# Narrower windows for the first edge pass, in three stretches of the sorted edge list

A Trainium2 kernel in raw Bass, reviewed for correctness before it was run.

## The reference

~~~python
import numpy as np
import jax
import jax.numpy as jnp
def _softmax(x, axis=-1):
    return jax.nn.softmax(x, axis=axis)
def _gelu(x):
    return jax.nn.gelu(x, approximate=True)
def _silu(x):
    return jax.nn.silu(x)
def _sigmoid(x):
    return jax.nn.sigmoid(x)
def _layernorm(x, axis=-1, eps=1e-05):
    m = jnp.mean(x, axis=axis, keepdims=True)
    v = jnp.var(x, axis=axis, keepdims=True)
    return (x - m) / jnp.sqrt(v + eps)
def _scatter_add(tgt, idx, src, axis=0):
    return tgt.at[idx].add(src)
def _segment_sum(src, seg, n):
    return jax.ops.segment_sum(src, seg, n)
kernel_name = 'mk_gnn_preln_d2_gnn_r8_b36beb'
def setup_inputs(seed: int=0):
    np.random.seed(seed)
    _w = jnp.asarray
    def _rec_inputs():
        import jax
        import jax.numpy as jnp
        _gk = jax.random.key(seed)
        x = -0.000202 + 1 * jax.random.normal(jax.random.fold_in(_gk, 1), (12500, 64), jnp.float32)
        src = jax.random.randint(jax.random.fold_in(_gk, 2), (400000,), 0, 12500, jnp.int32)
        dst = jnp.minimum((12500 * jax.random.uniform(jax.random.fold_in(_gk, 3), (400000,)) ** 2.0).astype(jnp.int32), 99999)
        _o = jnp.argsort(dst, stable=True)
        src = src[_o]
        dst = dst[_o]
        edge_attr_64 = 5.93493e-05 + 1.00006 * jax.random.normal(jax.random.fold_in(_gk, 11), (400000, 64), jnp.float32)
        return (x, src, dst, edge_attr_64)
    x, src, dst, edge_attr_64 = _rec_inputs()
    def _L0_gnn_setup():
        import jax, jax.numpy as jnp
        import numpy as np
        N_NODES = 12500
        N_EDGES = 150000
        D_NODE = 64
        D_EDGE = 64
        HIDDEN = 128
        EPS = 1e-05
        def _layer_norm(h, g, b):
            mu = jnp.mean(h, axis=-1, keepdims=True)
            var = jnp.mean(jnp.square(h - mu), axis=-1, keepdims=True)
            return (h - mu) * jax.lax.rsqrt(var + EPS) * g + b
        key = jax.random.key(seed)
        ks = jax.random.split(key, 10)
        d_in = D_NODE + D_EDGE
        s0 = 1.0 / np.sqrt(d_in)
        s1 = 1.0 / np.sqrt(HIDDEN)
        return {'x': jax.random.normal(ks[0], (N_NODES, D_NODE), dtype=jnp.float32), 'edge_index': jax.random.randint(ks[1], (2, N_EDGES), 0, N_NODES, dtype=jnp.int64), 'edge_attr': jax.random.normal(ks[2], (N_EDGES, D_EDGE), dtype=jnp.float32), 'W0': jax.random.uniform(ks[3], (d_in, HIDDEN), jnp.float32, -s0, s0), 'b0': jnp.zeros((HIDDEN,), jnp.float32), 'W1': jax.random.uniform(ks[4], (HIDDEN, HIDDEN), jnp.float32, -s1, s1), 'b1': jnp.zeros((HIDDEN,), jnp.float32), 'W2': jax.random.uniform(ks[5], (HIDDEN, D_NODE), jnp.float32, -s1, s1), 'b2': jnp.zeros((D_NODE,), jnp.float32), 'ln_g': jnp.ones((D_NODE,), jnp.float32), 'ln_b': jnp.zeros((D_NODE,), jnp.float32)}
    _L0_gnn_all = _L0_gnn_setup()
    _L0_gnn_in = {k: v for k, v in _L0_gnn_all.items() if k in ('W0', 'b0', 'W1', 'b1', 'W2', 'b2', 'ln_g', 'ln_b')}
    del _L0_gnn_all
    def _L1_gnn_setup():
        import jax, jax.numpy as jnp
        import numpy as np
        N_NODES = 12500
        N_EDGES = 125000
        D = 64
        def _glorot(key, shape):
            lim = 1.0 / np.sqrt(shape[0])
            return jax.random.uniform(key, shape, dtype=jnp.float32, minval=-lim, maxval=lim)
        def _sage_conv(h, src, dst, deg_inv, Wl, bl, Wr):
            agg = jax.ops.segment_sum(h[src], dst, num_segments=h.shape[0]) * deg_inv
            return agg @ Wl + bl + h @ Wr
        key = jax.random.key(seed)
        ks = jax.random.split(key, 12)
        x = jax.random.normal(ks[0], (N_NODES, D), dtype=jnp.float32)
        edge_index = jax.random.randint(ks[1], (2, N_EDGES), 0, N_NODES, dtype=jnp.int64)
        inp = {'x': x, 'edge_index': edge_index}
        names = ['W1l', 'b1', 'W1r', 'W2l', 'b2', 'W2r', 'W3l', 'b3', 'W3r']
        k = 2
        for i in range(3):
            inp[names[3 * i]] = _glorot(ks[k], (D, D))
            k += 1
            inp[names[3 * i + 1]] = jnp.zeros((D,), dtype=jnp.float32)
            inp[names[3 * i + 2]] = _glorot(ks[k], (D, D))
            k += 1
        return inp
    _L1_gnn_all = _L1_gnn_setup()
    _L1_gnn_in = {k: v for k, v in _L1_gnn_all.items() if k in ('W1l', 'b1', 'W1r', 'W2l', 'b2', 'W2r', 'W3l', 'b3', 'W3r')}
    del _L1_gnn_all
    return {'x': x, 'src': src, 'dst': dst, 'edge_attr_64': edge_attr_64, 'L0_gnn_W0': _L0_gnn_in['W0'], 'L0_gnn_b0': _L0_gnn_in['b0'], 'L0_gnn_W1': _L0_gnn_in['W1'], 'L0_gnn_b1': _L0_gnn_in['b1'], 'L0_gnn_W2': _L0_gnn_in['W2'], 'L0_gnn_b2': _L0_gnn_in['b2'], 'L0_gnn_ln_g': _L0_gnn_in['ln_g'], 'L0_gnn_ln_b': _L0_gnn_in['ln_b'], 'L1_gnn_W1l': _L1_gnn_in['W1l'], 'L1_gnn_b1': _L1_gnn_in['b1'], 'L1_gnn_W1r': _L1_gnn_in['W1r'], 'L1_gnn_W2l': _L1_gnn_in['W2l'], 'L1_gnn_b2': _L1_gnn_in['b2'], 'L1_gnn_W2r': _L1_gnn_in['W2r'], 'L1_gnn_W3l': _L1_gnn_in['W3l'], 'L1_gnn_b3': _L1_gnn_in['b3'], 'L1_gnn_W3r': _L1_gnn_in['W3r']}
def reference(x, src, dst, edge_attr_64, L0_gnn_W0, L0_gnn_b0, L0_gnn_W1, L0_gnn_b1, L0_gnn_W2, L0_gnn_b2, L0_gnn_ln_g, L0_gnn_ln_b, L1_gnn_W1l, L1_gnn_b1, L1_gnn_W1r, L1_gnn_W2l, L1_gnn_b2, L1_gnn_W2r, L1_gnn_W3l, L1_gnn_b3, L1_gnn_W3r):
    import jax
    import jax.numpy as jnp
    def _L0_gnn_ref(x, edge_index, edge_attr, W0, b0, W1, b1, W2, b2, ln_g, ln_b):
        import jax, jax.numpy as jnp
        import numpy as np
        N_NODES = 12500
        N_EDGES = 150000
        D_NODE = 64
        D_EDGE = 64
        HIDDEN = 128
        EPS = 1e-05
        def _layer_norm(h, g, b):
            mu = jnp.mean(h, axis=-1, keepdims=True)
            var = jnp.mean(jnp.square(h - mu), axis=-1, keepdims=True)
            return (h - mu) * jax.lax.rsqrt(var + EPS) * g + b
        col = edge_index[1]
        agg = jax.ops.segment_sum(edge_attr, col, num_segments=N_NODES)
        h = jnp.concatenate([x, agg], axis=-1)
        h = jax.nn.relu(h @ W0 + b0)
        h = jax.nn.relu(h @ W1 + b1)
        h = h @ W2 + b2
        h = _layer_norm(h, ln_g, ln_b)
        return h + x
    def _L1_gnn_ref(x, edge_index, W1l, b1, W1r, W2l, b2, W2r, W3l, b3, W3r):
        import jax, jax.numpy as jnp
        import numpy as np
        N_NODES = 12500
        N_EDGES = 125000
        D = 64
        def _glorot(key, shape):
            lim = 1.0 / np.sqrt(shape[0])
            return jax.random.uniform(key, shape, dtype=jnp.float32, minval=-lim, maxval=lim)
        def _sage_conv(h, src, dst, deg_inv, Wl, bl, Wr):
            agg = jax.ops.segment_sum(h[src], dst, num_segments=h.shape[0]) * deg_inv
            return agg @ Wl + bl + h @ Wr
        src, dst = (edge_index[0], edge_index[1])
        n = x.shape[0]
        deg = jax.ops.segment_sum(jnp.ones((src.shape[0],), dtype=x.dtype), dst, num_segments=n)
        deg_inv = (1.0 / jnp.maximum(deg, 1.0))[:, None]
        h = jax.nn.relu(_sage_conv(x, src, dst, deg_inv, W1l, b1, W1r))
        h = jax.nn.relu(_sage_conv(h, src, dst, deg_inv, W2l, b2, W2r))
        return _sage_conv(h, src, dst, deg_inv, W3l, b3, W3r)
    edge_index = jnp.stack([src, dst])
    h = jnp.maximum(_layernorm(x, axis=-1), 0.0)
    x = x + _L0_gnn_ref(h, edge_index, edge_attr_64, L0_gnn_W0, L0_gnn_b0, L0_gnn_W1, L0_gnn_b1, L0_gnn_W2, L0_gnn_b2, L0_gnn_ln_g, L0_gnn_ln_b)
    h = jnp.maximum(_layernorm(x, axis=-1), 0.0)
    x = x + _L1_gnn_ref(h, edge_index, L1_gnn_W1l, L1_gnn_b1, L1_gnn_W1r, L1_gnn_W2l, L1_gnn_b2, L1_gnn_W2r, L1_gnn_W3l, L1_gnn_b3, L1_gnn_W3r)
    return x
_drawn_inputs = setup_inputs
def setup_inputs(seed=0):
    import zlib
    import numpy as np
    out = dict(_drawn_inputs(seed))
    spreads = {'L0_gnn_b0': (0.0, 0.322),
     'L0_gnn_b1': (0.0, 0.1),
     'L0_gnn_b2': (0.0, 0.1),
     'L0_gnn_ln_g': (1.0, 0.2),
     'L0_gnn_ln_b': (0.0, 0.1),
     'L1_gnn_b1': (0.0, 0.785),
     'L1_gnn_b2': (0.0, 0.291),
     'L1_gnn_b3': (0.0, 0.1)}
    factors = {}
    for name, (base, spread) in spreads.items():
        noise = np.random.default_rng([zlib.crc32(name.encode()), seed]).standard_normal(out[name].shape)
        drawn = base * np.exp(spread * noise) if base else spread * noise
        out[name] = jnp.asarray(drawn.astype(out[name].dtype))
    for name, factor in factors.items():
        out[name] = (out[name] * factor).astype(out[name].dtype)
    return out
~~~

## The kernel before

This version passed the check below.

Parts that the change does not touch are left out, as marked.

~~~python
from contextlib import ExitStack
from math import ceil, sqrt
import numpy as np
import concourse.bass as bass
from concourse import mybir
F32 = mybir.dt.float32
BF16 = mybir.dt.bfloat16
F16 = mybir.dt.float16
I32 = mybir.dt.int32
U8 = mybir.dt.uint8
ALU = mybir.AluOpType
ACT = mybir.ActivationFunctionType
AX = mybir.AxisListType.X
P = 128
D = 64
HID = 128
EPS = 1e-5
T = 5
GE = T * P
BG = 5
RING = 5
BODY = 25
WIN = 64
OH_SLOTS = 5
LAG = 2
CP, J = 125, 4
CH = CP * J
COLS = 128
GSLOT = 4
MAX_BLOCKS = 82
ROUND = 12582912.0
class Region:
    def __init__(self, k, w, units, first_tile, first_block, first_unit, first_quantum, first_base):
        self.k, self.w, self.units, self.pairs = k, w, units, 0
        self.first_tile, self.first_block, self.first_unit = first_tile, first_block, first_unit
# ... lines 36 to 41 left out
    blocks = property(lambda self: 2 * self.pairs)
def plan(n_nodes, n_edges):
    n_tiles = n_edges // P
    regions, t, b, u, q, s = [], 0, 0, 0, 0, 0
# ... lines 46 to 55 left out
                break
        if (n_tiles - end) / T < 2 * (b + 2) + 6 or b + 4 > MAX_BLOCKS:
            units = max(x for x in range(units) if (n_tiles - t - 2 * x * k) % T == 0
                        and (n_tiles - t - 2 * x * k) / T >= (2 * (b + 2) + 3 if x else 2 * b + 3))
            if units:
                regions.append(Region(k, w, units, t, b, u, q, s))
                regions[-1].pairs = 1
            return regions
        if not regions or (regions[-1].k, regions[-1].w) != (k, w):
            regions.append(Region(k, w, units, t, b, u, q, s))
        r = regions[-1]
        r.pairs += 1
        t, b, u = end, b + 2, u + 2 * units
        q += 2 * units * len(r.quanta)
        s += 2 * r.padded
def gnn_kernel(nc, x, src, dst, edge_attr, W0, b0, W1, b1, W2, b2, ln_g, ln_b,
               W1l, c1, W1r, W2l, c2, W2r, W3l, c3, W3r, out):
    N = x.shape[0]
    E = src.shape[0]
    NT = E // P
    NG = E // GE
    Q = max(q for q in range(1, P + 1) if NG % q == 0)
    S = NG // Q
    TR = S * T
    NC = N // CH
    NR = NC * J
    NIT = NG // BODY
    NWIN = -(-N // WIN)
    WIDE = (NWIN + COLS // WIN) * WIN
    RE = TR * P
    regions = plan(N, E)
    last = regions[-1]
    TD = last.first_tile + last.tiles
    NB = last.first_block + last.blocks
    NU = last.first_unit + last.blocks * last.units
    NQ = last.first_quantum + last.blocks * last.units * len(last.quanta)
    NBASE = last.first_base + last.blocks * last.padded
    G = (NT - TD) // T
    BBASE = NBASE + 4 * ceil(G / 4)
    ALL_BASES = BBASE + NB
    PAIRED = 2 * NB
    REST4 = (G - PAIRED - 3) // 4
    REST = PAIRED + 4 * REST4
    WMAX = max(r.w for r in regions)
    KW = max(r.k * r.w for r in regions)
    KMAX = max(r.k for r in regions)
    assert N % CH == 0 and E % GE == 0 and NG % BODY == 0 and (NT - TD) % T == 0 and G >= PAIRED + 3
    assert WMAX * NR <= 2048 and KMAX * P <= 256 and 2 * (NU + G + NG + NB) <= NR * D
    OHB = KW * NR + KMAX * P
    slot_uses = [len(range(s, G, GSLOT)) for s in range(GSLOT)]
    with ExitStack() as ctx:
        def sb(name, shape, dt=F32):
            return ctx.enter_context(nc.sbuf_tensor(name, shape, dt))
        def sem(name):
            return ctx.enter_context(nc.semaphore(name))
        agg_h = sb("agg_h", [P, max(WIDE, 3 * RE, NR * D)])
        NRD = NR * D
        CB = COLS * NR // 2
# ... lines 114 to 169 left out
        QUARTER = COLS // 4
        QB = QUARTER * NR // 4
# ... lines 172 to 174 left out
        psum = ctx.enter_context(nc.psum_tensor("psum", [P, 8, 512], F32))
        ps = [psum[:, i, :] for i in range(8)]
        PROD, TURN, WBANK = 4, 5, 6
        tile_dram = nc.dram_tensor("tile_dram", [3, NT], F32).ap()
        base_dram = nc.dram_tensor("base_dram", [ALL_BASES], I32).ap()
        deg_dram = nc.dram_tensor("deg_dram", [N], F32).ap()
        dinv_dram = nc.dram_tensor("dinv_dram", [N], F32).ap()
        resid_dram = nc.dram_tensor("resid_dram", [CP, NRD], F32).ap()
        tables = [nc.dram_tensor(f"h_table{i}", [N, D], F32).ap() for i in range(3)]
        x1_dram = nc.dram_tensor("x1_dram", [N, D], F32).ap()
        count_dram = nc.dram_tensor("count_dram", [NB, CP, COLS * NR], U8).ap()
# ... lines 186 to 283 left out
        N_W = 18
# ... lines 285 to 311 left out
        def load_attr(sp, s, group, landed):
            sp.dma_start(ring[:, s, :], attr_v[bass.ds(group, 1)].rearrange("o p r -> (o p) r")).then_inc(landed, 16)
        def store_out(sp, k):
            n = 2 * NC + k
# ... lines 316 to 323 left out
        def to_bf16(eng, layer, b, c, q):
            eng.wait_ge(s_quarter[q], b * 16 + ((layer - 1) * NB + 1) * 16)
            eng.wait_ge(s_mul, b + (layer * NB + 1))
            copy, done = (nc.scalar.copy, s_cva) if q == 3 else (nc.vector.tensor_copy, s_cvd)
            copy(counts[c][:, q * QUARTER:(q + 1) * QUARTER, :], quarter[q].rearrange("p (d a) -> p d a", a=NR)).then_inc(done, 1)
        def next_block(r, b):
            n = b + (r.first_block + 1)
            return None if isinstance(n, int) and n == NB else n
        def copy_h(act, n):
            for k in range(NC):
                act.wait_ge(s_ht, n * NC + k + 1)
                nc.scalar.copy(agg_h[D:2 * D, cidx(k)].rearrange("f (p j) -> f j p", j=J),
                               ps[4 + k % 2][0:D, 0:CH].rearrange("f (j p) -> f j p", j=J)).then_inc(s_hc, 1)
        def transpose_h(pe, n):
            pe.wait_ge(s_h, n + 1)
            for k in range(NC):
                if k >= 2:
                    pe.wait_ge(s_hc, n * NC + k - 1)
                for j in range(J):
                    r = k * J + j
                    mm = nc.tensor.transpose(ps[4 + k % 2][0:D, j * CP:(j + 1) * CP], hrows[:, r * D:(r + 1) * D],
                                             ident[0:CP, 0:CP])
                mm.then_inc(s_ht, 1)
        def after_conv(dve, layer, k, output_rows, own):
            if layer == 2:
# ... lines 349 to 379 left out
        def _(sp):
# ... lines 381 to 430 left out
            sp.wait_ge(s_pass, 1)
            sp.dma_start(deg_dram.rearrange("(o n) -> o n", o=1), deg[:, 0:N]).then_inc(s_deg_st, 16)
            sp.wait_ge(s_bases_st, 16)
            sp.dma_start(bases[:, 0:ALL_BASES], base_dram.rearrange("(o n) -> o n", o=1)).then_inc(s_bases_ld, 16)
            sp.wait_ge(s_deg_st, 16)
            sp.dma_start(degs[0:CP, :], deg_dram.rearrange("(p c) -> p c", p=CP)).then_inc(s_deg_ld, 16)
# ... lines 437 to 491 left out
            for b in range(2):
                sp.wait_ge(s_store[b], 16 * len([n for n in range(3 * NC) if n % 2 == b]))
        @block.gpsimd
        def _(pool):
            nc.gpsimd.memset(ident[:], 0.0).then_inc(s_const, 1)
            nc.gpsimd.iota(iota[:], pattern=[[1, WIN]], base=0, channel_multiplier=0,
                           allow_small_or_imprecise_dtypes=True).then_inc(s_const, 1)
            nc.gpsimd.iota(iota16[:], pattern=[[1, max(P, WMAX * NR)]], base=0, channel_multiplier=0,
                           allow_small_or_imprecise_dtypes=True).then_inc(s_const, 1)
            nc.gpsimd.memset(ones[:], 1.0).then_inc(s_const, 1)
            nc.gpsimd.memset(ones16[:], 1.0).then_inc(s_const, 1)
            nc.gpsimd.memset(eps[:], EPS).then_inc(s_const, 1)
            pool.wait_ge(s_const, 6)
# ... lines 505 to 507 left out
            pool.wait_ge(s_w, 16 * N_W)
            nc.gpsimd.tensor_tensor(xrows, xrows, hrows, ALU.add).then_inc(s_resid, 1)
            pool.wait_ge(s_resid, 1)
            nc.gpsimd.tensor_tensor(rows3(xrows), rows3(xrows), feat(2), ALU.add).then_inc(s_resid, 1)
            pool.wait_ge(s_sq_in, 3)
            nc.gpsimd.tensor_tensor(rows3(yrows), rows3(yrows), feat(3), ALU.add).then_inc(s_x1, 1)
            pool.wait_ge(s_flag, 1)
            covered = pool.value_load(flag[0:1, 0:1], min_val=0, max_val=1)
            for layer in range(3):
                if layer == 0:
                    pool.wait_ge(s_tab, 16)
                else:
                    for b in range(2):
                        pool.wait_ge(s_store[b], 16 * len([n for n in range(layer * NC) if n % 2 == b]))
                table = tables[layer]
                def gather(slot, c, landed):
                    nc.gpsimd.indirect_dma_start(
                        out=gring[:, slot, c, :], out_offset=None, in_=table,
                        in_offset=bass.IndirectOffsetOnAxis(ap=idx[:, slot, c:c + 1], axis=0)).then_inc(landed, 16)
                def gather_group(g, s):
                    pool.wait_ge(s_idx, g + (layer * G + 1))
# ... lines 529 to 532 left out
                def store_step(r, built, multiplied, c):
                    if multiplied is not None:
                        b = multiplied + r.first_block
                        pool.wait_ge(s_banks, (multiplied + 1) * (r.units * len(r.quanta)) + (r.first_quantum + 2))
                        pool.sem_inc(s_go, 1)
                        nc.gpsimd.dma_start(count_dram[bass.ds(b, 1)].rearrange("o p n -> (o p) n"),
# ... lines 539 to 582 left out
        def _(act):
# ... lines 584 to 593 left out
            for m, (n, c) in enumerate(pieces):
                _, kind, to = turns[n]
                a, b = rows_of(kind, c)
                act.wait_ge(s_turn, m + 1)
                nc.scalar.copy(to[:, a:b, c], ps[m % 4][:, a:b]).then_inc(s_turned, 1)
            layernorm_roots(0)
            copy_h(act, 0)
# ... lines 601 to 603 left out
            for step in range(NC + 1):
                if step < NC:
                    k = step
                    act.wait_ge(s_m1, k + 1)
                    if k >= 2:
                        act.wait_ge(s_m2, k - 1)
                    nc.scalar.activation(hid_v[:, 0, k % 2, :], ps[k % 2][:, 0:CH], ACT.Relu, bias=bias[:, 0:1]).then_inc(s_a1, 1)
                if step >= 1:
                    k = step - 1
                    act.wait_ge(s_m2, k + 1)
                    if k >= 2:
                        act.wait_ge(s_m3, k - 1)
                    nc.scalar.activation(hid_v[:, 1, k % 2, :], ps[2 + k % 2][:, 0:CH], ACT.Relu, bias=bias[:, 1:2]).then_inc(s_a2, 1)
            layernorm_roots(1)
            layernorm_roots(2)
            act.wait_ge(s_nodes_t, 1)
            nc.scalar.copy(node_at[:], ps[WBANK][:, 0:NB]).then_inc(s_node_at, 1)
            copy_h(act, 1)
            act.wait_ge(s_x1_st, 16)
# ... lines 623 to 626 left out
            for layer in range(3):
                def copy_idx(g, s):
                    act.wait_ge(s_win, g + (layer * G + 1))
                    nc.scalar.copy(idx[:, s, :], who[:, bass.ds(g * T + TD, T)]).then_inc(s_idx, 1)
                def copy_quantum(r, b, u, q, c):
                    n = r.quanta[q]
# ... lines 633 to 635 left out
                    pair = ((u + c * r.units) * nq + q) % 2
                    act.wait_ge(s_built, at + 3)
                    if u == 0 and q == 0:
                        act.wait_ge(s_mul, b + (r.first_block + 1))
# ... lines 640 to 642 left out
                def copy_product(b):
                    act.wait_ge(s_mul, b + (layer * NB + 3))
                    act.wait_ge(s_tr, b + (layer * NB + 1))
                    nc.scalar.copy(prod[:], ps[PROD][:, 0:3 * D]).then_inc(s_prod, 1)
                def step(r, built, multiplied, c):
                    b = built if built is not None else multiplied
# ... lines 649 to 670 left out
                with act.Else():
                    with act.Fori(0, NG) as g:
                        act.wait_ge(w_add, (g + (layer + 1) * NG) * NWIN + 1)
                        nc.scalar.copy(idx[:, 0, :], who[:, bass.ds(g * T, T)]).then_inc(w_idx, 1)
                if layer == 2:
                    break
                for k in range(NC):
# ... lines 678 to 683 left out
                    if n >= 2:
                        act.wait_ge(s_parts, 1 + n - 1)
                    nc.scalar.copy(stage[0:CP, n % 2, :], ps[2 + k % 2][0:CP, 0:J * D]).then_inc(s_stage, 1)
                    nc.scalar.copy(parts[:, k * J:(k + 1) * J, 0, :],
                                   ps[2 + k % 2][0:CP, 0:J * D].rearrange("p (j f) -> p j f", f=D)).then_inc(s_hi, 1)
        @block.tensor
        def _(pe):
# ... lines 691 to 693 left out
            pe.sem_inc(s_mul, 2)
            pe.sem_inc(s_tr, 1)
            pe.wait_ge(s_flag_w, 1)
            nc.tensor.matmul(ps[7][:, 0:3], ones[0:1, :], flag_f[0:1, 1:4], start=True, stop=True).then_inc(s_flag_b, 1)
            for m, (n, c) in enumerate(pieces):
                row, kind, _ = turns[n]
                if m == 0 or pieces[m - 1][0] != n:
                    pe.wait_ge(s_row, n + 1)
                if m >= 4:
                    pe.wait_ge(s_turned, m - 3)
                cols = row[:, (c // T) * GE + c % T:(c // T + 1) * GE:T] if kind == "strided" else row[:, c * P:(c + 1) * P]
                nc.tensor.transpose(ps[m % 4][:, 0:Q], cols, ident[0:Q, 0:Q]).then_inc(s_turn, 1)
            transpose_h(pe, 0)
            pe.wait_ge(s_flag, 1)
            covered = pe.value_load(flag[0:1, 0:1], min_val=0, max_val=1)
            def window(tiles, oh, bank, done, with_deg=False):
                for t in range(T):
                    mm = nc.tensor.matmul(ps[bank][0:D, 0:WIN], tiles[:, t, :], onehot[:, oh, t, :],
                                          start=(t == 0), stop=(t == T - 1))
                if with_deg:
                    for t in range(T):
                        mm = nc.tensor.matmul(ps[bank][0:1, WIN:2 * WIN], ones16[:],
                                              onehot[:, oh, t, :].bitcast(BF16)[:, 1:2 * WIN:2],
                                              start=(t == 0), stop=(t == T - 1))
                mm.then_inc(done, 1)
            pe.wait_ge(s_turned, len(pieces))
            pe.wait_ge(s_hc, NC)
            with pe.If(covered == 1):
                with pe.Fori(0, NIT) as i:
                    for m in range(BODY):
                        pe.wait_ge(s_attr[m % RING], i * (16 * BODY // RING) + 16 * (m // RING + 1))
                        pe.wait_ge(s_oh, i * BODY + (m + 1))
                        window(tile_of[:, m % RING], m % OH_SLOTS, m % 5, s_mm, True)
            with pe.Else():
                with pe.Fori(0, NG) as g:
                    with pe.Fori(0, NWIN) as k:
                        pe.wait_ge(w_row, (g + 1) * 16)
                        pe.wait_ge(w_oh, g * NWIN + k + 1)
                        window(tile_of[:, 0], 0, 0, w_mm, True)
            pe.wait_ge(s_pass, 1)
            pe.wait_ge(s_w, 16 * N_W)
            for step in range(NC + 2):
                if step < NC:
                    k = step
                    if k >= 2:
                        pe.wait_ge(s_a1, k - 1)
                    nc.tensor.matmul(ps[k % 2][:, 0:CH], w0[:], agg_h[:, cidx(k)], start=True, stop=True).then_inc(s_m1, 1)
                if 1 <= step <= NC:
                    k = step - 1
                    pe.wait_ge(s_a1, k + 1)
                    if k >= 2:
                        pe.wait_ge(s_a2, k - 1)
                    nc.tensor.matmul(ps[2 + k % 2][:, 0:CH], w1[:], hid_v[:, 0, k % 2, :], start=True, stop=True).then_inc(s_m2, 1)
                if step >= 2:
                    k = step - 2
# ... lines 749 to 751 left out
                    for j in range(J):
                        mm = nc.tensor.matmul(ps[4 + k % 2][0:CP, j * D:(j + 1) * D], hid_v[:, 1, k % 2, j:CH:J], w2[:],
                                              start=True, stop=True)
                    mm.then_inc(s_m3, 1)
            pe.wait_ge(s_nodes, 1)
            for r, rows in zip(regions, nodes):
                mm = nc.tensor.transpose(ps[WBANK][:, r.first_block:r.first_block + r.blocks], rows, ident[0:r.blocks, 0:r.blocks])
            mm.then_inc(s_nodes_t, 1)
            transpose_h(pe, 1)
            pe.wait_ge(s_hc, 2 * NC)
            for layer in range(3):
# ... lines 763 to 767 left out
                def build(r, b, u, c):
                    nq = len(r.quanta)
                    pe.wait_ge(s_unit, b * r.units + (r.first_unit + u + 1))
                    for q, n in enumerate(r.quanta):
                        pair = ((u + c * r.units) * nq + q) % 2
                        pe.wait_ge(s_banks, b * (r.units * nq) + (r.first_quantum + u * nq + q + 1))
                        for half in range(2):
                            col = (2 * sum(r.quanta[:q]) + half * n) * NR
                            oh = unit_oh[(u + c * r.units) % 2]
                            for t in range(r.k):
                                mm = nc.tensor.matmul(psum[0:CP, 2 * pair + half, 0:n * NR],
                                                      oh[:, KW * NR + t * P:KW * NR + t * P + CP],
                                                      oh[:, t * r.w * NR + col:t * r.w * NR + col + n * NR],
                                                      start=(t == 0), stop=(t == r.k - 1))
                        mm.then_inc(s_built, 1)
                def multiply(b, c, first, end):
                    if first == 0:
                        pe.wait_ge(s_prod, b + (layer * NB + 1))
# ... lines 786 to 789 left out
                    if end == NR:
                        mm.then_inc(s_mul, 1)
                def turn(r, b):
                    at = b + (layer * NB + r.first_block)
                    pe.wait_ge(s_prod, at + 2)
                    pe.wait_ge(s_dadd, b + (layer * NB + r.first_block + 1))
                    pe.wait_ge(s_sel, b + (layer * NB + r.first_block + 1))
                    for i in range(3):
                        mm = nc.tensor.matmul(ps[TURN][0:D, 0:COLS], prod[:, (2 - i) * D:(3 - i) * D], sel[:],
                                              start=(i == 0), stop=(i == 2))
                    mm.then_inc(s_tr, 1)
                def step(r, built, multiplied, c):
                    pair = None
# ... lines 803 to 806 left out
                    if layer == 0 and built is not None:
                        spread = [NR * u // (r.units - 3) for u in range(r.units - 2)]
                        for u in range(r.units):
                            build(r, built, u, c)
                            if u == 0 and multiplied is not None:
                                pe.wait_ge(s_banks, (multiplied + 1) * (r.units * len(r.quanta)) + (r.first_quantum + 2))
                            if u <= r.units - 4 and multiplied is not None:
                                multiply(multiplied + r.first_block, 1 - c, spread[u], spread[u + 1])
# ... lines 815 to 818 left out
                    elif layer == 0:
                        pe.wait_ge(s_banks, (multiplied + 1) * (r.units * len(r.quanta)) + (r.first_quantum + 2))
                        multiply(multiplied + r.first_block, 1 - c, 0, NR)
                        turn(r, multiplied)
# ... lines 823 to 841 left out
                def to_rows(k):
# ... lines 843 to 846 left out
                    for j in range(J):
                        mm = nc.tensor.transpose(ps[2 + k % 2][0:CP, j * D:(j + 1) * D], column(slice(D, 2 * D), k, j),
                                                 ident[D:2 * D, D:2 * D])
                    mm.then_inc(s_tp, 1)
                for k in range(NC):
                    n = layer * NC + k
                    pe.wait_ge(s_scaled, n + 1)
                    if n >= 2:
                        pe.wait_ge(s_act, n - 1)
                    nc.tensor.matmul(ps[k % 2][0:D, 0:CH], wc[:, layer, :], agg_h[:, cidx(k)], start=True, stop=True).then_inc(s_conv, 1)
                    if k >= 1:
                        to_rows(k - 1)
# ... lines 859 to 861 left out
            for k in range(NC):
# ... lines 863 to 865 left out
                for j in range(J):
                    mm = nc.tensor.matmul(ps[k % 2][0:CP, j * D:(j + 1) * D], column(slice(0, P), k, j), wc[:, 2, :],
                                          start=True, stop=True)
                mm.then_inc(s_conv, 1)
        @block.vector
        def _(dve):
# ... lines 872 to 890 left out
            v.scalar_tensor_tensor(out=tile_hi[0:Q, :], in0=src_lo[0:Q, :], scalar=4.0 * N, in1=tile_hi[0:Q, :],
                                   op0=ALU.mult, op1=ALU.add).then_inc(s_tiles, 1)
            dve.wait_ge(s_tiles, 1)
            own(v.tensor_reduce(base_f[0:Q, :], tile_lo[0:Q, :].rearrange("q (s t) -> q s t", t=T), AX, ALU.min))
            own(ts(raw.bitcast(I32), rawf.bitcast(I32), 2, None, ALU.logical_shift_right))
            own(v.tensor_copy(prow, raw.bitcast(I32)))
            own(ts(raw.bitcast(I32), rawf.bitcast(I32), J - 1, None, ALU.bitwise_and))
            own(v.tensor_copy(arow, raw.bitcast(I32)))
            own(v.tensor_copy(rawf, rel_row))
            own(ts(raw, prow, 1.0 / CP, 0.5 / CP - 0.5, ALU.mult, ALU.add))
            own(ts(raw, raw, ROUND, None, ALU.add))
            own(ts(raw, raw, ROUND, None, ALU.subtract))
            own(v.scalar_tensor_tensor(out=arow, in0=raw, scalar=float(J), in1=arow, op0=ALU.mult, op1=ALU.add))
            own(v.scalar_tensor_tensor(out=prow, in0=raw, scalar=-float(CP), in1=prow, op0=ALU.mult, op1=ALU.add))
            dve.wait_ge(s_tiles_ld, 32)
            rows_used = 0
            spans = row_work[:, 0:NU + G + NG + NB]
            least = row_work[:, NU + G + NG + NB:2 * (NU + G + NG + NB)]
            sets = [(r.first_tile, r.blocks * r.units, r.k, r.w) for r in regions] + [(TD, G, T, WIN), (0, NG, T, WIN)]
            starts = []
            for first, n, k, w in sets:
                view = lambda a: a[:, first:first + n * k].rearrange("o (n k) -> o n k", k=k)
                at = slice(rows_used, rows_used + n)
                own(v.tensor_reduce(least[:, at], view(lo_row), AX, ALU.min))
                own(v.tensor_reduce(spans[:, at], view(hi_row), AX, ALU.max))
                own(v.tensor_tensor(spans[:, at], spans[:, at], least[:, at], ALU.subtract))
                own(ts(spans[:, at], spans[:, at], float(w - 1), None, ALU.subtract))
                starts.append(rows_used)
                rows_used += n
            for r, at in zip(regions, starts):
                units = least[:, at:at + r.blocks * r.units].rearrange("o (b u) -> o b u", u=r.units)
                to = slice(rows_used + r.first_block, rows_used + r.first_block + r.blocks)
                own(v.tensor_reduce(least[:, to], units, AX, ALU.min))
                own(v.tensor_reduce(spans[:, to], units, AX, ALU.max))
                own(v.tensor_tensor(spans[:, to], spans[:, to], least[:, to], ALU.subtract))
                own(ts(spans[:, to], spans[:, to], float(COLS - r.w), None, ALU.subtract))
            own(v.tensor_reduce(flag_f[0:1, 0:1], spans, AX, ALU.max))
            own(ts(flag_f[0:1, 1:2], flag_f[0:1, 0:1], 0.0, None, ALU.is_le))
            own(ts(flag_f[0:1, 2:3], flag_f[0:1, 1:2], NR - 1.0, 1.0, ALU.mult, ALU.add))
            ts(flag_f[0:1, 3:4], flag_f[0:1, 1:2], -1.0, 1.0, ALU.mult, ALU.add).then_inc(s_flag_w, 1)
            own(ts(least, least, flag_f[0:1, 1:2], None, ALU.mult))
            for (first, n, k, w), at in zip(sets[:-1], starts):
                own(v.tensor_copy(hi_row[:, first:first + n * k].rearrange("o (n k) -> o n k", k=k),
                                  least[:, at:at + n].unsqueeze(2).to_broadcast([1, n, k])))
            dve.sem_inc(s_tbase, 1)
            for r, at in zip(regions, starts):
                own(v.tensor_copy(ubase[:, r.first_base:r.first_base + r.blocks * r.padded]
                                  .rearrange("o (b u) -> o b u", u=r.padded)[:, :, 0:r.units],
                                  least[:, at:at + r.blocks * r.units].rearrange("o (b u) -> o b u", u=r.units)))
            own(v.tensor_copy(gbase[:, 0:G], least[:, starts[-2]:starts[-2] + G]))
            own(v.tensor_copy(bbase, least[:, rows_used:rows_used + NB]))
            dve.sem_inc(s_bases, 1)
            dve.wait_ge(s_flag_b, 1)
            own(v.tensor_copy(flag_b[:, 0:3], ps[7][:, 0:3]))
            own(ts(base_f[0:Q, :], base_f[0:Q, :], flag_b[0:Q, 0:1], None, ALU.mult))
            v.tensor_tensor(rel_row.rearrange("q (s e) -> q s e", e=GE), drow.rearrange("q (s e) -> q s e", e=GE),
                            base_f[0:Q, :].unsqueeze(2).to_broadcast([Q, S, GE]), ALU.subtract).then_inc(s_row, 1)
            dve.wait_ge(s_tbase_ld, 16)
            own(v.tensor_tensor(by_tile(drow), by_tile(drow), tile_base[0:Q, :].unsqueeze(2).to_broadcast([Q, TR, P]), ALU.subtract))
            own(ts(arow, arow, flag_b[0:Q, 0:1], None, ALU.mult))
            v.scalar_tensor_tensor(out=arow, in0=drow, scalar=flag_b[0:Q, 1:2], in1=arow, op0=ALU.mult, op1=ALU.add).then_inc(s_row, 1)
            own(ts(prow, prow, flag_b[0:Q, 0:1], None, ALU.mult))
            own(v.scalar_tensor_tensor(out=prow, in0=rawf, scalar=flag_b[0:Q, 2:3], in1=prow, op0=ALU.mult, op1=ALU.add))
            dve.sem_inc(s_row, 3)
            dve.wait_ge(s_bases_st, 16)
            own(v.tensor_copy(base0[:, :, 0:BG], least[:, starts[-1]:starts[-1] + NG].rearrange("o (c g) -> o c g", g=BG)))
            own(v.tensor_copy(iota_run[:], iota[:]))
            dve.sem_inc(w_iota, 1)
            v.tensor_copy(flag[:], flag_f[0:1, 1:2]).then_inc(s_flag, 1)
            dve.wait_ge(s_flag, 1)
            covered = dve.value_load(flag[0:1, 0:1], min_val=0, max_val=1)
            def centre(n, rows, centred):
                own(v.tensor_reduce(stat[0:CP, 0, :], rows3(rows), AX, ALU.add))
                own(ts(stat[0:CP, 0, :], stat[0:CP, 0, :], 1.0 / D, None, ALU.mult))
                v.tensor_tensor(rows3(centred), rows3(rows), wide(stat[0:CP, 0, :]), ALU.subtract).then_inc(s_sq_in, 1)
                dve.wait_ge(s_sq, n + 1)
                v.tensor_reduce(stat[0:CP, 1, :], rows3(sq), AX, ALU.add).then_inc(s_var, 1)
                dve.wait_ge(s_root, n + 1)
                own(v.reciprocal(stat[0:CP, 2, :], stat[0:CP, 2, :]))
            def normed_relu():
                v.scalar_tensor_tensor(out=rows3(hrows), in0=rows3(hrows), scalar=0.0, in1=wide(stat[0:CP, 2, :]),
                                       op0=ALU.max, op1=ALU.mult).then_inc(s_h, 1)
            dve.wait_ge(s_x, 16)
            dve.wait_ge(s_turned, len(pieces))
            centre(0, xrows, hrows)
            normed_relu()
            own(v.memset(agg_h[0:D, :], 0.0))
            dve.wait_ge(s_resid_st, 16)
            dve.wait_ge(s_ht, NC)
            own(v.memset(deg, 0.0))
            for done in (s_add0, w_add, s_deg, w_deg, s_dadd):
                dve.sem_inc(done, 1)
            dve.sem_inc(s_add, 2)
            dve.sem_inc(s_cvd, 3)
            def one_hot(slot, values, numbers, done):
                v.tensor_tensor(onehot[:, slot, :, :], numbers[:, :].unsqueeze(1).to_broadcast([P, T, WIN]),
                                values.unsqueeze(2).to_broadcast([P, T, WIN]), ALU.is_equal).then_inc(done, 1)
            def add(at, n, bank, col, done, to=None):
                to = agg_h[0:D, :] if to is None else to
                v.tensor_tensor(to[:, bass.ds(at, n)], to[:, bass.ds(at, n)],
                                ps[bank][0:to.shape[0], col:col + n], ALU.add).then_inc(done, 1)
            def bases_of(row, first, n):
                return nc.values_load_multi_w_load_instructions(
                    row[0:1, bass.ds(first, n)], engines=[mybir.EngineType.DVE], min_val=0, max_val=N - 1,
                    skip_runtime_bounds_check_because="a base is one of dst")[1]
            def all_windows(n, table, with_deg):
                with dve.Fori(0, NG) as g:
                    dve.wait_ge(w_iota, (g + n * NG) * (NWIN + 1) + 1)
                    v.tensor_copy(iota_run[:], iota[:]).then_inc(w_iota, 1)
                    with dve.Fori(0, NWIN) as k:
                        at = (g + n * NG) * NWIN + k
                        dve.wait_ge(w_iota, (g + n * NG) * (NWIN + 1) + k + 2)
                        one_hot(0, table[:, bass.ds(g * T, T)], iota_run, w_oh)
                        dve.wait_ge(w_mm, at + 1)
                        dve.wait_ge(w_add, at + 1)
                        add(k * WIN, WIN, 0, 0, w_add)
                        if with_deg:
                            dve.wait_ge(w_deg, at + 1)
                            add(k * WIN, WIN, 0, WIN, w_deg, deg)
                        dve.wait_ge(w_oh, at + 1)
                        ts(iota_run[:], iota_run[:], float(WIN), None, ALU.add).then_inc(w_iota, 1)
                dve.wait_ge(w_add, (n + 1) * NG * NWIN + 1)
                if with_deg:
                    dve.wait_ge(w_deg, NG * NWIN + 1)
            with dve.If(covered == 1):
                with dve.Fori(0, NIT) as i:
                    for m in range(BODY + LAG):
                        if m < BODY:
                            one_hot(m % OH_SLOTS, rel0[:, bass.ds((i * BODY + m) * T, T)], iota, s_oh)
                        if m < LAG:
                            continue
                        a = m - LAG
                        if a % BG == 0:
                            base = bases_of(bases, (i * (BODY // BG) + a // BG) * 8, BG)
                        dve.wait_ge(s_mm, i * BODY + (a + 1))
                        dve.wait_ge(s_add0, i * BODY + (a + 1))
                        add(base[a % BG], WIN, a % 5, 0, s_add0)
                        dve.wait_ge(s_deg, i * BODY + (a + 1))
                        add(base[a % BG], WIN, a % 5, WIN, s_deg, deg)
                dve.wait_ge(s_add0, NG + 1)
                dve.wait_ge(s_deg, NG + 1)
            with dve.Else():
                all_windows(0, rel0, True)
            dve.sem_inc(s_pass, 1)
            dve.wait_ge(s_ub, 16 * len(regions))
            for r, ub, to in zip(regions, unit_bases, nodes):
                own(v.memset(to, -1.0))
                own(v.tensor_copy(ub, ub.bitcast(I32)))
                low = stat[0:r.blocks, 0, 0:1]
                own(v.tensor_reduce(low, ub[:, 0:r.units], AX, ALU.min))
                own(ts(ub, ub, low, None, ALU.subtract))
                own(v.tensor_tensor(to[:, 0:r.units * r.w].rearrange("b (u d) -> b u d", d=r.w),
                                    ub[:, 0:r.units].unsqueeze(2).to_broadcast([r.blocks, r.units, r.w]),
                                    iota[0:r.blocks, 0:r.w].unsqueeze(1).to_broadcast([r.blocks, r.units, r.w]), ALU.add))
# ... lines 1045 to 1049 left out
            for k in range(NC):
                dve.wait_ge(s_m3, k + 1)
                v.tensor_tensor(yrows[:, k * J * D:(k + 1) * J * D].rearrange("p (j f) -> p j f", f=D),
                                ps[4 + k % 2][0:CP, 0:J * D].rearrange("p (j f) -> p j f", f=D),
                                brow[0:CP, 0:1, :].to_broadcast([CP, J, D]), ALU.add).then_inc(s_y, 1)
            dve.wait_ge(s_y, NC)
            centre(1, yrows, yrows)
# ... lines 1057 to 1075 left out
            def output_rows(k):
# ... lines 1077 to 1079 left out
                stored(dve, n)
                v.tensor_tensor(stage[0:CP, n % 2, :], ps[k % 2][0:CP, 0:J * D], resid[0:CP, k % 2, :], ALU.add).then_inc(s_o, 1)
            for layer in range(3):
                def group_one_hot(g, s):
                    one_hot(s, key[:, bass.ds(g * T + TD, T)], iota, s_goh)
                def group_add(g, s, base, blocks):
                    dve.wait_ge(s_win, g + (layer * G + 1 + GSLOT))
                    dve.wait_ge(s_add, g + (layer * G + 2))
                    dve.wait_ge(s_dadd, blocks + (layer * NB + 1))
                    add(base, WIN, WBANK + s % 2, 0, s_add)
                def unit_one_hots(r, b, u, c):
# ... lines 1091 to 1105 left out
                def selection(r, b):
                    ts(sel[:], iota16[:, 0:COLS], node_at[:, bass.ds(b + r.first_block, 1)], None, ALU.is_equal).then_inc(s_sel, 1)
                def build_step(r, built, multiplied, c):
                    if built is None:
# ... lines 1110 to 1171 left out
_INS = ['x', 'src', 'dst', 'edge_attr_64', 'L0_gnn_W0', 'L0_gnn_b0', 'L0_gnn_W1', 'L0_gnn_b1', 'L0_gnn_W2', 'L0_gnn_b2',
        'L0_gnn_ln_g', 'L0_gnn_ln_b', 'L1_gnn_W1l', 'L1_gnn_b1', 'L1_gnn_W1r', 'L1_gnn_W2l', 'L1_gnn_b2', 'L1_gnn_W2r',
        'L1_gnn_W3l', 'L1_gnn_b3', 'L1_gnn_W3r']
def kernel(**inputs):
# ... lines 1176 to 1179 left out
    for name in _INS:
        a = np.ascontiguousarray(inputs[name])
        arrays[f"in_{name}"] = a
        args.append(nc.dram_tensor(f"in_{name}", a.shape, mybir.dt.from_np(a.dtype), kind="ExternalInput").ap())
    args.append(nc.dram_tensor("out_x", inputs['x'].shape, F32, kind="ExternalOutput").ap())
# ... lines 1185 to 1188 left out
~~~

## The change

The edges are sorted by destination, so early groups of 640 edges span few nodes and late groups span more. The change estimates the span per iteration with a five-sigma margin and splits the 25 iterations of the first aggregation pass into stretches whose window is 16, 32, 52 or 64 columns wide. The one-hot, the two matmuls and the two additions of each group then run at the stretch's width. The runtime coverage flag tests each group against its own width, so data that does not fit still takes the general path.

~~~diff
--- before.py
+++ after.py
@@ -67,8 +67,21 @@
         r.pairs += 1
         t, b, u = end, b + 2, u + 2 * units
         q += 2 * units * len(r.quanta)
         s += 2 * r.padded
+def window_widths(n_nodes, n_its, edges):
+    out, at = [], 0
+    for w in (16, 32, 52, WIN):
+        end = at
+        while end < n_its:
+            nodes = GE * 2 * n_nodes * (end + 1) / n_its / edges
+            if 1 + nodes + 5 * sqrt(nodes * 2 * n_nodes * (end + 1) / n_its / edges) > w and w < WIN:
+                break
+            end += 1
+        if end > at:
+            out.append((at, end - at, w))
+        at = end
+    return out
 def gnn_kernel(nc, x, src, dst, edge_attr, W0, b0, W1, b1, W2, b2, ln_g, ln_b,
                W1l, c1, W1r, W2l, c2, W2r, W3l, c3, W3r, out):
     N = x.shape[0]
     E = src.shape[0]
@@ -80,8 +93,9 @@
     NC = N // CH
     NR = NC * J
     NIT = NG // BODY
     NWIN = -(-N // WIN)
+    stretches = window_widths(N, NIT, E)
     WIDE = (NWIN + COLS // WIN) * WIN
     RE = TR * P
     regions = plan(N, E)
     last = regions[-1]
@@ -705,26 +719,27 @@
                 nc.tensor.transpose(ps[m % 4][:, 0:Q], cols, ident[0:Q, 0:Q]).then_inc(s_turn, 1)
             transpose_h(pe, 0)
             pe.wait_ge(s_flag, 1)
             covered = pe.value_load(flag[0:1, 0:1], min_val=0, max_val=1)
-            def window(tiles, oh, bank, done, with_deg=False):
+            def window(tiles, oh, bank, done, with_deg=False, w=WIN):
                 for t in range(T):
-                    mm = nc.tensor.matmul(ps[bank][0:D, 0:WIN], tiles[:, t, :], onehot[:, oh, t, :],
+                    mm = nc.tensor.matmul(ps[bank][0:D, 0:w], tiles[:, t, :], onehot[:, oh, t, 0:w],
                                           start=(t == 0), stop=(t == T - 1))
                 if with_deg:
                     for t in range(T):
-                        mm = nc.tensor.matmul(ps[bank][0:1, WIN:2 * WIN], ones16[:],
-                                              onehot[:, oh, t, :].bitcast(BF16)[:, 1:2 * WIN:2],
+                        mm = nc.tensor.matmul(ps[bank][0:1, WIN:WIN + w], ones16[:],
+                                              onehot[:, oh, t, 0:w].bitcast(BF16)[:, 1:2 * w:2],
                                               start=(t == 0), stop=(t == T - 1))
                 mm.then_inc(done, 1)
             pe.wait_ge(s_turned, len(pieces))
             pe.wait_ge(s_hc, NC)
             with pe.If(covered == 1):
-                with pe.Fori(0, NIT) as i:
-                    for m in range(BODY):
-                        pe.wait_ge(s_attr[m % RING], i * (16 * BODY // RING) + 16 * (m // RING + 1))
-                        pe.wait_ge(s_oh, i * BODY + (m + 1))
-                        window(tile_of[:, m % RING], m % OH_SLOTS, m % 5, s_mm, True)
+                for first, n, w in stretches:
+                    with pe.Fori(0, n) as i:
+                        for m in range(BODY):
+                            pe.wait_ge(s_attr[m % RING], i * (16 * BODY // RING) + 16 * (first * BODY // RING + m // RING + 1))
+                            pe.wait_ge(s_oh, i * BODY + (first * BODY + m + 1))
+                            window(tile_of[:, m % RING], m % OH_SLOTS, m % 5, s_mm, True, w)
             with pe.Else():
                 with pe.Fori(0, NG) as g:
                     with pe.Fori(0, NWIN) as k:
                         pe.wait_ge(w_row, (g + 1) * 16)
@@ -905,9 +920,11 @@
             dve.wait_ge(s_tiles_ld, 32)
             rows_used = 0
             spans = row_work[:, 0:NU + G + NG + NB]
             least = row_work[:, NU + G + NG + NB:2 * (NU + G + NG + NB)]
-            sets = [(r.first_tile, r.blocks * r.units, r.k, r.w) for r in regions] + [(TD, G, T, WIN), (0, NG, T, WIN)]
+            sets = [(r.first_tile, r.blocks * r.units, r.k, r.w) for r in regions] + [(TD, G, T, WIN)]
+            sets += [(first * BODY * T, n * BODY, T, w) for first, n, w in stretches]
+            n_regions = len(regions)
             starts = []
             for first, n, k, w in sets:
                 view = lambda a: a[:, first:first + n * k].rearrange("o (n k) -> o n k", k=k)
                 at = slice(rows_used, rows_used + n)
@@ -928,17 +945,17 @@
             own(ts(flag_f[0:1, 1:2], flag_f[0:1, 0:1], 0.0, None, ALU.is_le))
             own(ts(flag_f[0:1, 2:3], flag_f[0:1, 1:2], NR - 1.0, 1.0, ALU.mult, ALU.add))
             ts(flag_f[0:1, 3:4], flag_f[0:1, 1:2], -1.0, 1.0, ALU.mult, ALU.add).then_inc(s_flag_w, 1)
             own(ts(least, least, flag_f[0:1, 1:2], None, ALU.mult))
-            for (first, n, k, w), at in zip(sets[:-1], starts):
+            for (first, n, k, w), at in zip(sets[:n_regions + 1], starts):
                 own(v.tensor_copy(hi_row[:, first:first + n * k].rearrange("o (n k) -> o n k", k=k),
                                   least[:, at:at + n].unsqueeze(2).to_broadcast([1, n, k])))
             dve.sem_inc(s_tbase, 1)
             for r, at in zip(regions, starts):
                 own(v.tensor_copy(ubase[:, r.first_base:r.first_base + r.blocks * r.padded]
                                   .rearrange("o (b u) -> o b u", u=r.padded)[:, :, 0:r.units],
                                   least[:, at:at + r.blocks * r.units].rearrange("o (b u) -> o b u", u=r.units)))
-            own(v.tensor_copy(gbase[:, 0:G], least[:, starts[-2]:starts[-2] + G]))
+            own(v.tensor_copy(gbase[:, 0:G], least[:, starts[n_regions]:starts[n_regions] + G]))
             own(v.tensor_copy(bbase, least[:, rows_used:rows_used + NB]))
             dve.sem_inc(s_bases, 1)
             dve.wait_ge(s_flag_b, 1)
             own(v.tensor_copy(flag_b[:, 0:3], ps[7][:, 0:3]))
@@ -952,9 +969,9 @@
             own(ts(prow, prow, flag_b[0:Q, 0:1], None, ALU.mult))
             own(v.scalar_tensor_tensor(out=prow, in0=rawf, scalar=flag_b[0:Q, 2:3], in1=prow, op0=ALU.mult, op1=ALU.add))
             dve.sem_inc(s_row, 3)
             dve.wait_ge(s_bases_st, 16)
-            own(v.tensor_copy(base0[:, :, 0:BG], least[:, starts[-1]:starts[-1] + NG].rearrange("o (c g) -> o c g", g=BG)))
+            own(v.tensor_copy(base0[:, :, 0:BG], least[:, starts[n_regions + 1]:starts[n_regions + 1] + NG].rearrange("o (c g) -> o c g", g=BG)))
             own(v.tensor_copy(iota_run[:], iota[:]))
             dve.sem_inc(w_iota, 1)
             v.tensor_copy(flag[:], flag_f[0:1, 1:2]).then_inc(s_flag, 1)
             dve.wait_ge(s_flag, 1)
@@ -981,11 +998,11 @@
             for done in (s_add0, w_add, s_deg, w_deg, s_dadd):
                 dve.sem_inc(done, 1)
             dve.sem_inc(s_add, 2)
             dve.sem_inc(s_cvd, 3)
-            def one_hot(slot, values, numbers, done):
-                v.tensor_tensor(onehot[:, slot, :, :], numbers[:, :].unsqueeze(1).to_broadcast([P, T, WIN]),
-                                values.unsqueeze(2).to_broadcast([P, T, WIN]), ALU.is_equal).then_inc(done, 1)
+            def one_hot(slot, values, numbers, done, w=WIN):
+                v.tensor_tensor(onehot[:, slot, :, 0:w], numbers[:, 0:w].unsqueeze(1).to_broadcast([P, T, w]),
+                                values.unsqueeze(2).to_broadcast([P, T, w]), ALU.is_equal).then_inc(done, 1)
             def add(at, n, bank, col, done, to=None):
                 to = agg_h[0:D, :] if to is None else to
                 v.tensor_tensor(to[:, bass.ds(at, n)], to[:, bass.ds(at, n)],
                                 ps[bank][0:to.shape[0], col:col + n], ALU.add).then_inc(done, 1)
@@ -1012,22 +1029,24 @@
                 dve.wait_ge(w_add, (n + 1) * NG * NWIN + 1)
                 if with_deg:
                     dve.wait_ge(w_deg, NG * NWIN + 1)
             with dve.If(covered == 1):
-                with dve.Fori(0, NIT) as i:
-                    for m in range(BODY + LAG):
-                        if m < BODY:
-                            one_hot(m % OH_SLOTS, rel0[:, bass.ds((i * BODY + m) * T, T)], iota, s_oh)
-                        if m < LAG:
-                            continue
-                        a = m - LAG
-                        if a % BG == 0:
-                            base = bases_of(bases, (i * (BODY // BG) + a // BG) * 8, BG)
-                        dve.wait_ge(s_mm, i * BODY + (a + 1))
-                        dve.wait_ge(s_add0, i * BODY + (a + 1))
-                        add(base[a % BG], WIN, a % 5, 0, s_add0)
-                        dve.wait_ge(s_deg, i * BODY + (a + 1))
-                        add(base[a % BG], WIN, a % 5, WIN, s_deg, deg)
+                for first, n, w in stretches:
+                    with dve.Fori(0, n) as i:
+                        done = first * BODY
+                        for m in range(BODY + LAG):
+                            if m < BODY:
+                                one_hot(m % OH_SLOTS, rel0[:, bass.ds(i * (BODY * T) + (done + m) * T, T)], iota, s_oh, w)
+                            if m < LAG:
+                                continue
+                            a = m - LAG
+                            if a % BG == 0:
+                                base = bases_of(bases, i * (BODY // BG * 8) + (done + a) // BG * 8, BG)
+                            dve.wait_ge(s_mm, i * BODY + (done + a + 1))
+                            dve.wait_ge(s_add0, i * BODY + (done + a + 1))
+                            add(base[a % BG], w, a % 5, 0, s_add0)
+                            dve.wait_ge(s_deg, i * BODY + (done + a + 1))
+                            add(base[a % BG], w, a % 5, WIN, s_deg, deg)
                 dve.wait_ge(s_add0, NG + 1)
                 dve.wait_ge(s_deg, NG + 1)
             with dve.Else():
                 all_windows(0, rel0, True)
~~~

## The check

The check is the build for the chip, then a run in the instruction-level simulator with its race detector on. The run must end, and the outputs must be finite and agree with the reference within bounds. The ways it can end:

A. it passes
B. a data race: two accesses to the same memory (SBUF, PSUM or DRAM) that nothing orders, a PSUM bank conflict among them
C. a semaphore race: a wait that different increments can meet, or an increment or clear that is not ordered with a wait and can change what the wait sees
D. deadlock or hang: instructions wait on each other for ever, whether the build finds the cycle, the simulator stops, or the run times out
E. NaN or inf turns up in an output or on the way
F. wrong values: finite, but they differ from the reference by more than the check allows
G. a read of memory that was never written or still holds another tile's data, or an access out of bounds
H. the build refuses the kernel: no space, an operand or instruction that the hardware rules do not allow, or a check of the builder such as low-precision accumulation
I. the chip stops the program with an error

## The review, before the run

**Plan, with numbers.** N=12500 and E=400000 give NT=3125, NG=625 and NIT=25. In `window_widths`, `nodes` is 1.6(end+1) and the square root is 0.0632(end+1), so the test is 1+1.916(end+1) > w. Width 16 holds through 7 iterations, 32 through 16, and 52 through all 25. The stretches are (0,7,16), (7,9,32) and (16,9,52). They tile 0..25 without gap or overlap, and the 64 stretch is empty and skipped.

**Does the data fit?** This place deserves the least trust. A miss clears the flag and sends the pass through 625×196 trips of `all_windows`, which is correct but very long in a simulator.
- With dst = N·u², 640 consecutive edges at fraction p span about 40p nodes, with deviation about 1.58p.
- At the end of each stretch the allowed span `w - 1` is 15 against 11.2±0.44, 31 against 25.6±1.01, and 51 against 40±1.58.
- The margins are about 8.6, 5.3 and 7 deviations, and only a few tens of groups lie near the tight one. The `1 +` covers integer flooring.

**Coverage flag and bases.** `sets` now ends with three entries in place of one.
- Their groups number 175+225+225 = 625, so `rows_used` and the `row_work` split stay as they were.
- Tile offsets `first * BODY * T` are 0, 875 and 2000, and the last set ends at 3125.
- The old `sets[:-1]`, `starts[-2]` and `starts[-1]` became `sets[:n_regions + 1]`, `starts[n_regions]` and `starts[n_regions + 1]`. These name the same sets, and the stretch rows are contiguous, so the `base0` copy reads all NG bases.

**Semaphore counts.**
- `s_attr`: each ring slot gets 5 loads per iteration, 80 counts. The wait is `i*80 + 16*(5*first + m//5 + 1)`, the old value at iteration first+i.
- `s_oh`, `s_mm`, `s_add0` and `s_deg` all carry `first * BODY` and run on across stretches. The final waits for NG+1 match 625 increments plus the initial one. Nothing on the SP side needs to change.

**Indices.** `rel0` starts at i·125+(done+m)·5, which is T times the global group. The base row is i·40+(done+a)//5·8. `done` is a multiple of 25 and a a multiple of 5 there, so the division is exact.

**One-hot slots.** Before `one_hot` for m, the vector engine has waited on `s_mm` for group m−3, so the reader of m−5 in the same slot is done. At a stretch boundary the LAG tail has drained the last group.

**PSUM banks.** The PE reaches bank m%5 only after `s_oh` for m. That one-hot is issued after the `s_add0` and `s_deg` waits that prove the additions through m−4 are finished. The PE runs at most two groups ahead of an addition, so the banks differ. The feature and degree groups share a bank, but they run one after the other. A start flag clears accumulate bits and not data (the Trainium skill, "PSUM — Partial Sum Buffer"), so the finished feature columns survive.

**Unwritten bytes.** The PE writes 0:w and 64:64+w. `add` reads exactly those with `add(..., w, a % 5, 0, ...)` and `add(..., w, a % 5, WIN, ..., deg)`. One-hot columns past w are never read here, and later calls use the default width 64 and write the full slot first.

**Shapes and dtype.** `onehot[:, oh, t, 0:w]` has unit inner step, and `.bitcast(BF16)[:, 1:2 * w:2]` of it yields w high halves, which is bf16 1.0 or 0. The one-hot's strided output [P, T, w] is an ordinary pattern.

**Names.** `done`, `first`, `n` and `w` are rebound in the block bodies, but the shown helpers that use those names take them as parameters or bind them themselves, apart from the lambda `view`, which is called only within its own loop trip.

**Registers and code size.** There are three sequential `Fori` loops per engine instead of one. The later layers already run such loops per region.

**Numerics.** Dropped columns could only have added zeros when the flag is 1, so the sums are unchanged.

Chances: A 0.93, B 0.01, C 0.01, D 0.015, E 0.005, F 0.01, G 0.005, H 0.01, I 0.005.

Forecast: A

## The result

The version passed the check.

## Which parts matter

Each of these was run through the same check:

- the change without its part at lines 715 to 726 (from `mm = nc.tensor.matmul(ps[bank][0:1, WIN:2 * WIN], ones16[:],`) of the kernel before: read memory that it had not written, or went out of bounds ("RuntimeError: Attempt to read data for sbuf tensor onehot (id: 13) accessed memory that's partially uninitialized")
- the change without its part at lines 985 to 1029 (from `def one_hot(slot, values, numbers, done):`) of the kernel before: read memory that it had not written, or went out of bounds ("RuntimeError: Attempt to read data for psum tensor psum (id: 1) accessed memory that's partially uninitialized")

## Why

**No reader may be wider than its writer.** For one group the same `w` governs what `one_hot` writes, what `window` reads and writes, and what `add` reads. The first stretch has w = 16, the second 32, the third 52. Both runs with a part left out broke this agreement and failed, so these two parts are necessary.

**Producer to matmul.** `one_hot` writes `onehot[:, slot, :, 0:w]`, and the matmuls read `onehot[:, oh, t, 0:w]` and its bf16 view `[:, 1:2 * w:2]`. Without the tensor-engine part (the degree operands and the loop over `stretches`), `window(...)` falls back to `w=WIN` and reads 64 columns of which the vector engine has written 16. The simulator stopped with "sbuf tensor onehot (id: 13) accessed memory that's partially uninitialized".

**Matmul to addition.** The tensor engine writes columns 0:w and 64:64+w of the bank. The additions take `add(base[a % BG], w, a % 5, 0, s_add0)` and the same with column `WIN` for `deg`. Without the vector-engine part, the one-hots are full width again, but the additions read 64 columns each from banks holding only w fresh ones, and the simulator refused a read of `psum`.

The message does not say which read it was. The earlier transposes `ps[m % 4][:, 0:Q]` with Q = 125 had already written columns 0 to 124 of banks 0 to 3. So columns 125 to 127, under the degree addition, are the likeliest unwritten ones in the lines shown. If so, the wide feature addition would have taken in old transpose data with no complaint.

**The narrow path really ran.** On the `Else` branch both engines use the default width, so neither part left out could have mattered there. Both failures therefore show that `covered == 1` on the checked inputs: every group fitted its own 16, 32 or 52 columns. The estimate agrees, with allowed spans of 15, 31 and 51 against means of about 11.2, 25.6 and 40.

**The flag tests the width that is used.** `sets += [(first * BODY * T, n * BODY, T, w) for first, n, w in stretches]` feeds each stretch's width into `w - 1`. Had the old `(0, NG, T, WIN)` stayed, a group spanning 20 nodes in the first stretch could pass the flag, where no other set catches it, and lose edges (not run).

**Positions in `sets`.** With three stretches, the old `sets[:-1]` would also have copied two stretches' bases over `hi_row`, and `starts[-2]` would have named the second stretch instead of the set at `TD`. `sets[:n_regions + 1]` and `starts[n_regions]` avoid both (slip not run). The stretches hold 175 + 225 + 225 = 625 groups, so the single `base0` copy still reads all of them in order.

**Counts across the loops.** Each wait carries `first * BODY` or `done`, so s_oh, s_mm, s_add0 and s_deg run on to 625, and `dve.wait_ge(s_add0, NG + 1)` is met with the initial increment. For `s_attr`, `first * BODY // RING` adds exactly five loads per slot per earlier iteration.

**Reuse of slots and banks.** `one_hot` for group m comes after the vector engine has waited on `s_mm` for m−3, so the matmul of m−5 has left the slot. It also comes after waits proving the additions through m−4 finished. Groups m−3, m−2 and m−1 may still have additions open, and all three lie in other banks modulo 5. The last trip of a stretch drains its matmuls as the last trip of the old loop did.

**Not settled.** The speed gain was not shown. How the flag behaves on other seeds, and the fallback path under this version, were not run.

## On a chip

Here the simulator stopped at unwritten bytes. The Trainium skill, "PSUM — Partial Sum Buffer", says that a start flag clears bits and leaves old data readable, so on a chip an addition wider than its matmul would take in old columns and could give wrong sums with no error. A matmul wider than its one-hot, with the additions still at w, would only fill columns that are not read here. The speed on a chip is not shown. The collision-free overlap of the engines on the five banks rests on the code's waits and on the simulator's race detector; no hardware run is shown.

## The review in hindsight

The forecast was right. The deciding step was "The PE writes 0:w and 64:64+w." with the matching statement about `add`, together with "One-hot columns past w are never read here". The two runs with a part left out failed at exactly these two links.

The estimate of the spans, named as the place of least trust, also held: both failures can arise only on the covered branch.

One statement went further than its proof. "The PE runs at most two groups ahead of an addition" is three by the waits alone: the review's own preceding sentence proves additions finished only through m−4. The figure of two also needs the vector engine's queue order, in which the addition for m−3 stands before the one-hot for m. With five banks the conclusion stands.

The review also did not note that banks 0 to 4 already held data from the earlier transposes, so part of a too-wide read would have met stale values and not unwritten ones.

## What to carry to other kernels

When a window is narrowed, follow one width through every link: what the producer writes, what the matmul reads and writes, and what the evacuation reads. Leaving either engine at the old width failed here as a read of unwritten memory. Do not count on that error where a PSUM bank was used before, because a new start flag leaves old data in place (the Trainium skill, "PSUM — Partial Sum Buffer").
